# A change to a kernel

A Trainium2 kernel in raw Bass. Each change is traced through the code before it is run; then its result is given, and at the end why.

## The inputs

The reference program's inputs, by name, type and shape:

~~~text
dense_ctx: float32 [2048, 16]
ids: int32 [2048, 40]
tbl_0: float32 [1000, 32]
tbl_1: float32 [12500, 32]
tbl_2: float32 [1250, 32]
tbl_3: float32 [1250, 32]
tbl_4: float32 [12500, 32]
tbl_5: float32 [125000, 32]
tbl_6: float32 [125000, 32]
tbl_7: float32 [125000, 32]
tbl_8: float32 [12500, 32]
tbl_9: float32 [1250, 32]
tbl_10: float32 [1000, 32]
tbl_11: float32 [12500, 32]
tbl_12: float32 [12500, 32]
tbl_13: float32 [12500, 32]
tbl_14: float32 [125000, 32]
tbl_15: float32 [125000, 32]
tbl_16: float32 [1250, 32]
tbl_17: float32 [125000, 32]
tbl_18: float32 [12500, 32]
tbl_19: float32 [12500, 32]
tbl_20: float32 [12500, 32]
tbl_21: float32 [12500, 32]
tbl_22: float32 [1250, 32]
tbl_23: float32 [1250, 32]
tbl_24: float32 [1000, 32]
tbl_25: float32 [12500, 32]
tbl_26: float32 [12500, 32]
tbl_27: float32 [1250, 32]
tbl_28: float32 [1250, 32]
tbl_29: float32 [12500, 32]
tbl_30: float32 [1000, 32]
tbl_31: float32 [12500, 32]
tbl_32: float32 [12500, 32]
tbl_33: float32 [12500, 32]
tbl_34: float32 [1000, 32]
tbl_35: float32 [12500, 32]
tbl_36: float32 [1250, 32]
tbl_37: float32 [1250, 32]
tbl_38: float32 [1000, 32]
tbl_39: float32 [1000, 32]
W_top1: float32 [796, 512]
b_top1: float32 [512]
W_top2: float32 [512, 256]
b_top2: float32 [256]
W_top3: float32 [256, 1]
L0_rec_bilinear_matrices: float32 [780, 32, 32]
~~~

## The kernel

This version passes the check below. Parts that the changes do not touch are left out, as marked.

~~~python
import numpy as np
import concourse.bass as bass
import concourse.mybir as mybir
from contextlib import ExitStack
F32 = mybir.dt.float32
F16 = mybir.dt.float16
BF16 = mybir.dt.bfloat16
I32 = mybir.dt.int32
ALU = mybir.AluOpType
ACT = mybir.ActivationFunctionType
P = 128
FIELDS, DIM = 40, 32
BATCH, DENSE = 2048, 16
H1, H2 = 512, 256
CF = P // DIM
CHUNKS = FIELDS // CF
PAIRS = FIELDS * (FIELDS - 1) // 2
ROWS = [512, 512, 512, 512]
OFF = [sum(ROWS[:o]) for o in range(len(ROWS))]
BLOCKS = len(ROWS)
# ... lines 21 to 34 stand in the diff
assert NU % UPT < UPT and NU % UPT and DENSE == CF * CF
# ... lines 36 to 51 stand in the diff
assert len(SLOT) == NU
CYCLES, FIRST_CYCLE = [], []
for _o in range(BLOCKS):
    _k = 0
    FIRST_CYCLE.append(len(CYCLES))
# ... lines 57 to 63 stand in the diff
G = len(CYCLES)
FIRST_CYCLE.append(G)
# ... lines 66 to 80 stand in the diff
        _j = max(CF * _lo, _i + 1)
        if _j < CF * _hi + CF:
            W1_LOADS.append((_t, DIM * (_i - CF * _a) + CF * _slot + _j - CF * _lo, pair(_i, _j), CF * _hi + CF - _j))
    if _lo == _a:
        for _r, _q, _p in back_pairs(_a):
            W1_LOADS.append((_t, DIM * _r + CF * _slot + _q, _p, 1))
for _r in range(CF):
    W1_LOADS.append((ZT - 1, DIM * _r + CF * DENSE_SLOT, PAIRS + CF * _r, CF))
MLP_LOADS = len(W1_LOADS) + 4
KC, KP = 10, 125
GROUPS = [[36, 37, 38, 39], [0, 2, 3], [24, 9, 22, 23], [28, 30, 27]]
LOOKED = [f for fs in GROUPS for f in fs]
# ... lines 93 to 100 stand in the diff
    return [f for f in range(CF) if not any(CF * a + f in GROUPS[q] for q in looks_of(o, a))]
GATHERED = {(o, c): gathered_fields(o, a) for o in range(BLOCKS) for c, a in enumerate(CHUNK_OF_STEP)}
def pieces(fields):
    found = []
    for f in fields:
        J, q = f // CF, f % CF
        if found and found[-1][0] == J and found[-1][2] == q and found[-1][1] != 1:
            found[-1] = (J, found[-1][1], q + 1)
        else:
            found.append((J, q, q + 1))
    return found
RINGED = CHUNK_OF_STEP[1:-1]
MLP_DEPTH = [ZT] * (H1 // P) + [H1 // P] * (H2 // P) + [H2 // P]
# ... lines 114 to 124 stand in the diff
    for job in jobs:
# ... lines 126 to 132 stand in the diff
            done += weight[job]
    assert at < last
def mlp_jobs(o, js=range(RESULTS)):
    return [("mlp", o, j) for j in js]
def place_at(job, counts):
    JOBS.append(job)
    i = 0
    for g, n in counts:
# ... lines 141 to 156 stand in the diff
JOB_PARTS = {job: depth(job) for job in JOBS}
LOOK_ORDER = [job[1:] for job in JOBS if job[0] == "look"]
LOOK_PART = {(o, q, k): n * KC + k for n, (o, q) in enumerate(LOOK_ORDER) for k in range(KC)}
assert all(LOOK_ORDER.index((o, q)) >= 0 for q in range(len(GROUPS)) for o in range(FIRST_LOOK[q], BLOCKS))
SPLIT = {q: n for n, q in enumerate(SPLIT_ORDER)}
TURN_AT = {g: [] for g in range(-2, G)}
for _o in range(BLOCKS):
    for _c in range(CHUNKS):
        if GATHERED[(_o, _c)]:
            TURN_AT[max(-2, CYCLE_OF[(_o, FIRST_UNIT[_c])] - (3 if _o else 2))].append((_o, _c))
# ... lines 167 to 182 stand in the diff
    at = o + GATHER_ORDER[o].index((c, f)) / len(GATHER_ORDER[o]) - LEAD
    b = int(at)
    return int(FIRST_CYCLE[b] + (at - b) * (FIRST_CYCLE[b + 1] - FIRST_CYCLE[b])) if at > 0 else 0
DUE = {(o, c, f): due(o, c, f) for o in range(BLOCKS) for c, f in GATHER_ORDER[o]}
assert all(at + 6 <= g or at == 0 for (o, c, f), at in DUE.items() for g in TURN_AT if (o, c) in TURN_AT[g])
BURST = 4
U_SLOTS = 3
U_USERS = []
for _g in range(-2, G):
    if 0 <= _g + 1 < G:
        U_USERS += [("half", _g + 1, 0), ("half", _g + 1, 1)]
# ... lines 194 to 200 stand in the diff
def spread_hots():
# ... lines 202 to 211 stand in the diff
def x_slot(o, J):
    return (o * len(RINGED) + RINGED.index(J)) % X_SLOTS
def turned_with(slot, n):
    return sum((ROWS[o] // P) * len(GATHERED[(o, c)]) for o, c in TURNS[:n + 1] if TURN[(o, c)] % R_SLOTS == slot)
def dlrm_tower(nc, dense_ctx, ids, tables, W_top1, b_top1, W_top2, b_top2, W_top3, bil, out):
    with ExitStack() as ctx:
        def sb(name, shape, dt=F32):
            return ctx.enter_context(nc.sbuf_tensor(name, shape, dt))
        def ps(name, shape):
# ... lines 221 to 224 left out
        idx = sb("idx", [P, BATCH // P, FIELDS], I32)
        idx_h = sb("idx_h", [P, BATCH // P, NL], F16)
        ident_h = sb("ident_h", [P, P], F16)
        idx_wide = [sb(f"idx_wide{n}", [KP, CF, NB], F16) for n in range(2)]
        row_of = sb("row_of", [P, KC])
        row_of_i = sb("row_of_i", [P, KC], I32)
        tabs = sb("tabs", [P, NL, 3, KC * DIM], BF16)
        ones = sb("ones", [KP, ONES, CF, NB], BF16)
        rows = sb("rows", [P, R_SLOTS, SUBS, CF, DIM])
        x_T = sb("x_T", [P, X_SLOTS, NB])
        x_look = sb("x_look", [P, 3, NB])
        x_twin = sb("x_twin", [P, 2, NB])
        W = sb("W", [P, W_COLS])
        prod = sb("prod", [P, P_SLOTS, 2, NB])
        z = sb("z", [P, Z_SLOTS, NB])
        W1 = sb("W1", [P, ZT, H1])
        W2 = sb("W2", [P, H1 // P, H2])
        W3 = sb("W3", [P, H2 // P])
        b1 = sb("b1", [P, H1 // P])
        b2 = sb("b2", [P, H2 // P])
        h1 = sb("h1", [P, H1 // P, NB])
        h2 = sb("h2", [P, H2 // P, NB])
        prods = prod[:].rearrange("p s r n -> p (s r n)")
# ... lines 248 to 256 stand in the diff
        y = h2[0:1, 0, :]
        dense = sb("dense", [P, SUBS, CF, DIM])
        ident = sb("ident", [P, P])
        select = sb("select", [P, 2 * DIM - CF])
        idx_rows = nc.dram_tensor("idx_rows", (NL, BATCH), F16).ap()
        U = ps("U", [P, 2 * U_SLOTS, NB])
        bank_z = ps("bank_z", [P, NB])
        misc = ps("misc", [P, NB])
        ids_loaded, ids_rest_loaded = sem("ids_loaded"), sem("ids_rest_loaded")
        W_zeroed, stage_zeroed, W1_zeroed = sem("W_zeroed"), sem("stage_zeroed"), sem("W1_zeroed")
        select_zeroed, constants, rows_zeroed = sem("select_zeroed"), sem("constants"), sem("rows_zeroed")
        ident_made, row_of_made = sem("ident_made"), sem("row_of_made")
        tabs_landed = [sem(f"tabs_landed{q}") for q in range(len(GROUPS))]
        hi_split, rest_made, mid_split, mid_rest_made, low_split = (
            sem("hi_split"), sem("rest_made"), sem("mid_split"), sem("mid_rest_made"), sem("low_split"))
        idx_h_made, idx_h_rest_made, idx_T_full, idx_T_made = sem("idx_h_made"), sem("idx_h_rest_made"), sem("idx_T_full"), sem("idx_T_made")
        ident_h_made, wide_full, wide_made = sem("ident_h_made"), sem("wide_full"), sem("wide_made")
        idx_stored = sem("idx_stored")
# ... lines 275 to 280 left out
        W_landed = [sem(f"W_landed{c}") for c in range(CHUNKS)]
# ... lines 282 to 286 left out
        dense_loaded = sem("dense_loaded")
        block = ctx.enter_context(nc.Block())
        def load_tab(queue, q, f):
            queue.dma_start(stage[q][0:VOCAB[f] // KC, GROUPS[q].index(f), :],
                            tables[f].rearrange("(p k) d -> p (k d)", k=KC)).then_inc(tabs_landed[q], 16)
        def group_cols(q):
            at = LOOKED.index(GROUPS[q][0])
            return slice(at, at + len(GROUPS[q]))
        def tab_cols(h):
# ... lines 296 to 331 stand in the diff
                    sp.wait_ge(ones_made, (n - 1) * KC)
                sp.dma_start(idx_wide[n % 2][:, 0:len(GROUPS[q]), 0:ROWS[o]],
                             idx_rows[group_cols(q), OFF[o]:OFF[o] + ROWS[o]].partition_broadcast(KP)
                             ).then_inc(wide_landed[n % 2], 16)
            def load_dense(o):
                if o:
                    sp.wait_ge(summed, FIRST_CYCLE[o])
                for t in range(ROWS[o] // P):
                    sp.dma_start(dense[:, t, :, CF * DENSE_SLOT:],
                                 dense_ctx[OFF[o] + t * P:OFF[o] + t * P + P, :].rearrange("p (r s) -> p r s", s=CF)
                                 ).then_inc(dense_loaded, 16)
            def store_y(o):
                sp.wait_ge(misc_kept, JOB[("mlp", o, RESULTS - 1)] + 1)
                sp.dma_start(out[OFF[o]:OFF[o] + ROWS[o], :].rearrange("n o -> o n"), y[0:1, 0:ROWS[o]]
                             ).then_inc(y_stored, 16)
            load_tab(sp, 0, 36)
            load_tab(sp, 0, 37)
            sp.wait_ge(stage_zeroed, 1)
# ... lines 350 to 394 stand in the diff
            sp.wait_ge(y_stored, 16 * BLOCKS)
        @block.gpsimd
        def _(pool):
            nc.gpsimd.memset(ident[:], 0.0).then_inc(ident_made, 1)
            nc.gpsimd.iota(row_of_i[:], pattern=[[1, KC]], base=0, channel_multiplier=KC).then_inc(row_of_made, 1)
            pool.wait_ge(ident_made, 1)
            nc.gpsimd.affine_select(out=ident[:], in_=ident[:], compare_op=ALU.not_equal, fill=1.0, base=0,
                                    pattern=[[-1, P]], channel_multiplier=1).then_inc(ident_made, 1)
# ... lines 403 to 410 stand in the diff
                    field = CF * CHUNK_OF_STEP[c] + f
                    if DUE[(o, c, f)]:
                        pool.wait_ge(summed, DUE[(o, c, f)])
                    if n == FIRST_TURN[1] and f == GATHERED[(o, c)][0]:
                        pool.wait_ge(ids_rest_loaded, 16)
                    for t in range(ROWS[o] // P):
                        nc.gpsimd.indirect_dma_start(
                            out=rows[:, n % R_SLOTS, t, f, :], out_offset=None, in_=tables[field][:, :],
                            in_offset=bass.IndirectOffsetOnAxis(
# ... lines 420 to 422 left out
                        if sum(begun) % BURST == 0:
                            pool.wait_ge(gathered[n % R_SLOTS], 16 * begun[n % R_SLOTS])
        @block.scalar
        def _(act):
            def split_hi(q):
                fs = group_cols(q)
                act.wait_ge(tabs_landed[q], 16 * len(GROUPS[q]))
                for h in range(2):
                    nc.scalar.activation(tabs[0:KP, fs, 0, tab_cols(h)], stage[q][0:KP, :, tab_cols(h)], ACT.Copy
                                         ).then_inc(hi_split, 1)
            def split_mid(q):
                fs = group_cols(q)
                for h in range(2):
                    act.wait_ge(rest_made, 2 * SPLIT[q] + h + 1)
                    nc.scalar.activation(tabs[0:KP, fs, 1, tab_cols(h)], rest[q][0:KP, :, tab_cols(h)], ACT.Copy
                                         ).then_inc(mid_split, 1)
            def keep_z(o, t):
                act.wait_ge(summed, CYCLE_OF[(o, min(NU, t * UPT + UPT) - 1)] + 1)
# ... lines 441 to 447 left out
                nc.scalar.activation(z[:, at % Z_SLOTS, 0:ROWS[o]], bank_z[:, 0:ROWS[o]], ACT.Copy
                                     ).then_inc(z_kept, 1)
            def keep_turn(o, c):
                n, N = TURN[(o, c)], ROWS[o]
                at = 2 * (U_USE[("turn", o, c)] % U_SLOTS)
                J = CHUNK_OF_STEP[c]
                if free_of(o, J):
                    act.wait_ge(multiplied, free_of(o, J))
                act.wait_ge(turned, n + 1)
                for _, lo, hi in pieces([CF * J + f for f in GATHERED[(o, c)]]):
                    last = nc.scalar.activation(x_of(o, J)[lo * DIM:hi * DIM, :], U[lo * DIM:hi * DIM, at, 0:N],
                                                ACT.Copy)
                last.then_inc(turn_kept, 1)
            def keep_look(o, q):
                act.wait_ge(ones_used, LOOK_PART[(o, q, KC - 1)] + 1)
                for J, lo, hi in pieces(GROUPS[q]):
                    if free_of(o, J):
                        act.wait_ge(multiplied, free_of(o, J))
                    last = nc.scalar.activation(x_of(o, J)[lo * DIM:hi * DIM, :], misc[lo * DIM:hi * DIM, 0:ROWS[o]],
                                                ACT.Copy)
                last.then_inc(misc_kept, 1)
            def wait_kept(o, J):
                c = CHUNK_OF_STEP.index(J)
                if GATHERED[(o, c)]:
                    act.wait_ge(turn_kept, TURN[(o, c)] + 1)
                for q in looks_of(o, J):
                    act.wait_ge(misc_kept, JOB[("look", o, q)] + 1)
            def copy_twin(n):
                (o, a), N = TWINS[n], ROWS[TWINS[n][0]]
                if n:
                    act.wait_ge(multiplied, 2 * (TWIN_CYCLE[n - 1] + 1))
                wait_kept(o, a + 1)
                for r in range(CF):
                    nc.scalar.activation(x_twin[r * DIM:(r + 1) * DIM, 1, 0:N],
                                         x_of(o, a + 1)[(CF - 1 - r) * DIM:(CF - r) * DIM, :], ACT.Copy)
                for r in range(2):
                    nc.scalar.activation(x_twin[r * DIM:(r + 1) * DIM, 0, 0:N],
                                         x_of(o, a + 1)[(CF - 1 - r) * DIM:(CF - r) * DIM, :], ACT.Copy)
            def mix_twin(n):
                (o, a), N = TWINS[n], ROWS[TWINS[n][0]]
                wait_kept(o, a)
                nc.scalar.activation(x_twin[2 * DIM:, 0, 0:N], x_of(o, a)[2 * DIM:, :], ACT.Copy
                                     ).then_inc(twin_copied, 1)
            def keep_mlp(o, j, bank):
                N = ROWS[o]
                act.wait_ge(mlp_full, o * RESULTS + j + 1)
                if j < H1 // P:
                    done = nc.scalar.activation(h1[:, j, 0:N], bank[:, 0:N], ACT.Relu, bias=b1[:, j:j + 1])
                elif j < RESULTS - 1:
# ... lines 497 to 499 left out
                    done = nc.scalar.activation(h2[:, m, 0:N], bank[:, 0:N], ACT.Relu, bias=b2[:, m:m + 1])
                else:
                    done = nc.scalar.activation(y[0:1, 0:N], bank[0:1, 0:N], ACT.Copy)
                done.then_inc(misc_kept, 1)
            act.wait_ge(wide_full, 1)
            nc.scalar.activation(idx_wide[0][:], U[0:KP, 2:2 + CF, :], ACT.Copy).then_inc(wide_made, 1)
            nc.scalar.activation(dense[:].rearrange("p t r d -> p t (r d)"),
                                 ident[:].unsqueeze(1).to_broadcast([P, SUBS, P]), ACT.Copy, scale=0.0)
            nc.scalar.activation(W1[:].rearrange("p t n -> p (t n)").rearrange("p (b n) -> p b n", n=P),
                                 ident[:].unsqueeze(1).to_broadcast([P, ZT * H1 // P, P]), ACT.Copy, scale=0.0
                                 ).then_inc(W1_zeroed, 1)
            split_hi(0)
            split_mid(0)
            act.wait_ge(idx_T_full, 1)
            nc.scalar.activation(idx_T, U[0:NL, 0:BATCH // NB, :].rearrange("p b n -> p (b n)"), ACT.Copy
# ... lines 515 to 527 stand in the diff
                        split_hi(q)
                    if g == at + 1:
                        split_mid(q)
                if g >= 1:
                    o, ks = CYCLES[g - 1]
                    if ks[-1] % UPT == UPT - 1 or ks[-1] == NU - 1:
                        keep_z(o, ks[-1] // UPT)
                if g == G:
                    break
                for kind, o, j, i in MISC_AT.get(g, []):
                    if i == JOB_PARTS[(kind, o, j)] - 1:
                        if kind == "look":
                            keep_look(o, j)
                        else:
                            keep_mlp(o, j, misc)
# ... lines 543 to 556 stand in the diff
            nc.vector.memset(stage[1][3 * DIM:, 0:1, :], 0.0).then_inc(stage_zeroed, 1)
            dve.wait_ge(ident_made, 2)
# ... lines 559 to 566 stand in the diff
                for at, f, n in runs:
                    last = nc.vector.tensor_copy(idx_h[:, t0:t1, at:at + n], idx[:, t0:t1, f:f + n])
                return last
            dve.wait_ge(ids_loaded, 16)
            to_half(0, ROWS[0] // P, beside[:1]).then_inc(idx_h_made, 1)
            for a in range(0, CHUNKS, 2):
                zero = nc.vector.memset(W[:, w_col(a, a):w_col(a, a) + P], 0.0)
            zero.then_inc(W_zeroed, 1)
            def split_rest(q):
                fs = group_cols(q)
                for h in range(2):
                    dve.wait_ge(hi_split, 2 * SPLIT[q] + h + 1)
                    nc.vector.tensor_tensor(rest[q][0:KP, :, tab_cols(h)], stage[q][0:KP, :, tab_cols(h)],
                                            tabs[0:KP, fs, 0, tab_cols(h)], ALU.subtract).then_inc(rest_made, 1)
            def split_low(q):
                fs = group_cols(q)
                for h in range(2):
                    dve.wait_ge(mid_split, 2 * SPLIT[q] + h + 1)
                    nc.vector.tensor_tensor(tabs[0:KP, fs, 2, tab_cols(h)], rest[q][0:KP, :, tab_cols(h)],
                                            tabs[0:KP, fs, 1, tab_cols(h)], ALU.subtract).then_inc(low_split, 1)
            def one_hot(o, q, k):
                N, fs = ROWS[o], GROUPS[q]
                n, job = LOOK_PART[(o, q, k)], LOOK_ORDER.index((o, q))
                if k == 0:
                    if job == 0:
                        dve.wait_ge(wide_made, 1)
                    else:
                        dve.wait_ge(wide_landed[job % 2], 16 * ((job + 1) // 2))
                if n >= ONES:
                    dve.wait_ge(ones_used, n - ONES + 1)
                nc.vector.tensor_scalar(ones[:, n % ONES, 0:len(fs), 0:N], idx_wide[job % 2][:, 0:len(fs), 0:N],
                                        row_of[0:KP, k:k + 1], None, ALU.is_equal).then_inc(ones_made, 1)
            def multiply(g, h):
                o, ks = CYCLES[g]
                N = ROWS[o]
# ... lines 602 to 606 left out
                Js = [UNITS[k][1] for k in ks]
                m = 0
                while m < len(ks):
                    n = 1
                    if UNITS[ks[m]][0] == Js[m]:
                        if h == 0:
                            nc.vector.tensor_tensor(to[:, 0, m * N:(m + 1) * N], U[:, at, m * N:(m + 1) * N],
                                                    x_of(o, Js[m]), ALU.mult)
                            last = nc.vector.tensor_tensor(to[:, 1, m * N:(m + 1) * N],
                                                           U[:, at + 1, m * N:(m + 1) * N],
                                                           x_twin[:, 0, 0:N], ALU.mult)
                        else:
                            last = nc.vector.tensor_tensor(to[:, :, m * N:(m + 1) * N],
                                                           U[:, at:at + 2, m * N:(m + 1) * N],
                                                           x_twin[:, :, 0:N], ALU.mult)
                    else:
                        while (m + n < len(ks) and UNITS[ks[m + n]][0] != Js[m + n]
                               and Js[m] in RINGED and Js[m + n] in RINGED
# ... lines 625 to 630 left out
                        last = nc.vector.tensor_tensor(
# ... lines 632 to 635 left out
                last.then_inc(multiplied, 1)
            dve.wait_ge(row_of_f_made, 1)
            for k in range(ONES):
                one_hot(0, 0, k)
            dve.wait_ge(ids_rest_loaded, 16)
            to_half(ROWS[0] // P, BATCH // P, beside[:1])
            to_half(0, BATCH // P, beside[1:]).then_inc(idx_h_rest_made, 1)
            split_rest(0)
            split_low(0)
# ... lines 645 to 660 stand in the diff
                last = nc.vector.memset(select[s * DIM:(s + 1) * DIM, at:at + 1], 1.0)
            last.then_inc(constants, 1)
            for g in range(-2, G):
# ... lines 664 to 676 stand in the diff
                N, fs = ROWS[o], GROUPS[q]
                n, job = LOOK_PART[(o, q, k)], JOB[("look", o, q)]
                if k == 0 and job:
                    pe.wait_ge(misc_kept, job)
                if o == FIRST_LOOK[q] and k % (KC // 2) == 0:
                    pe.wait_ge(low_split, 2 * SPLIT[q] + k // (KC // 2) + 1)
                pe.wait_ge(ones_made, n + 1)
                for part in range(3):
                    for s, field in enumerate(fs):
                        f = field % CF
                        last = nc.tensor.matmul(misc[f * DIM:(f + 1) * DIM, 0:N],
                                                tabs[0:KP, LOOKED.index(field), part, k * DIM:(k + 1) * DIM],
                                                ones[:, n % ONES, s, 0:N],
                                                start=(k == 0 and part == 0), stop=(k == KC - 1 and part == 2),
                                                skip_group_check=True)
                last.then_inc(ones_used, 1)
# ... lines 693 to 701 left out
            def turn(o, c):
                n = TURN[(o, c)]
                at = wait_U(("turn", o, c))
                pe.wait_ge(gathered[n % R_SLOTS], 16 * turned_with(n % R_SLOTS, n))
                for t in range(ROWS[o] // P):
                    last = nc.tensor.transpose(U[:, at, t * P:(t + 1) * P],
                                               rows[:, n % R_SLOTS, t].rearrange("p f d -> p (f d)"), ident[:])
                last.then_inc(turned, 1)
# ... lines 710 to 724 stand in the diff
                        at_W = w_col(a, UNITS[k][1])
                        if h == 0 and UNITS[k] == (a, a):
                            pe.wait_ge(twin_copied, TWINS.index((o, a)) + 1)
                        for r in (2 * h, 2 * h + 1):
                            row = slice(r * DIM, (r + 1) * DIM)
                            if UNITS[k] != (a, a):
                                last = nc.tensor.matmul(U[:, at + r % 2, m * N:(m + 1) * N], W[row, at_W:at_W + P],
                                                        x_of(o, a)[row, :], start=True, stop=True,
                                                        skip_group_check=True)
                                continue
                            for side in range(2):
                                own = side == 0 and r == 0 or side == 1 and r < CF - 1
                                x = x_of(o, a)[row, :] if own else x_twin[row, 1, 0:N]
                                last = nc.tensor.matmul(U[side * P // 2:(side + 1) * P // 2, at + r % 2,
                                                          m * N:(m + 1) * N],
                                                        W[row, at_W + side * P // 2:at_W + (side + 1) * P // 2], x,
                                                        start=True, stop=True, skip_group_check=True)
                    last.then_inc(U_made, 1)
            def sum_up(g):
                o, ks = CYCLES[g]
                N, t = ROWS[o], ks[0] // UPT
                if ks[0] % UPT == 0 and g:
                    pe.wait_ge(z_kept, o * ZT + t)
                pe.wait_ge(multiplied, 2 * g + 2)
                for m, k in enumerate(ks):
                    slot = SLOT[UNITS[k]]
                    sel = select[:, CF * (UPT - 1 - slot):CF * (UPT - 1 - slot) + DIM]
                    for r in range(CF):
                        last = nc.tensor.matmul(bank_z[r * DIM:(r + 1) * DIM, 0:N], sel,
                                                prod[:, (2 * g + r // 2) % P_SLOTS, r % 2, m * N:(m + 1) * N],
                                                start=(k == t * UPT), stop=(k % UPT == UPT - 1),
                                                skip_group_check=True)
                if ks[-1] == NU - 1:
                    pe.wait_ge(dense_loaded, 16 * sum(ROWS[:o + 1]) // P)
                    for h in range(N // P):
                        for r in range(CF):
                            last = nc.tensor.matmul(bank_z[r * DIM:(r + 1) * DIM, h * P:(h + 1) * P],
                                                    dense[:, h, r, :], ident[:], start=False, stop=True,
                                                    skip_group_check=True)
                last.then_inc(summed, 1)
            def mlp(o, j, t, bank):
                N, depth = ROWS[o], MLP_DEPTH[j]
# ... lines 767 to 777 left out
                last = nc.tensor.matmul(res, lhs, rhs, start=(t == 0), stop=(t == depth - 1), skip_group_check=True)
                if t == depth - 1:
                    last.then_inc(mlp_full, 1)
                elif j == H1 // P - 1:
                    last.then_inc(z_read, 1)
            pe.wait_ge(ident_h_made, 1)
            pe.wait_ge(idx_h_made, 1)
            for s in range(CF):
                for t in range(ROWS[0] // P):
                    last = nc.tensor.matmul(U[0:KP, 2 + s, t * P:(t + 1) * P],
                                            idx_h[:, t, s:s + 1].to_broadcast([P, KP]), ident_h[:],
                                            start=True, stop=True, skip_group_check=True)
            last.then_inc(wide_full, 1)
            for t in range(BATCH // P):
                if t == 0:
                    pe.wait_ge(idx_h_rest_made, 1)
                    pe.wait_ge(wide_made, 1)
# ... lines 795 to 801 stand in the diff
            pe.wait_ge(idx_T_made, 1)
            for g in range(-2, G):
                if 0 <= g + 1 < G:
                    project(g + 1)
                if g >= 1:
                    sum_up(g - 1)
                for kind, o, j, i in MISC_AT.get(g, []):
                    if kind == "look":
                        look(o, j, i)
# ... lines 811 to 816 left out
            o, n = BLOCKS - 1, JOB[("mlp", BLOCKS - 1, 0)]
# ... lines 818 to 833 left out
def kernel(**inputs):
# ... lines 835 to 838 left out
    for name, value in inputs.items():
# ... lines 840 to 843 left out
    dlrm_tower(nc, args["dense_ctx"], args["ids"], [args[f"tbl_{f}"] for f in range(FIELDS)], args["W_top1"],
# ... lines 845 to 847 left out
~~~

## The check

Each version is built for the chip and then run in the instruction-level simulator with its race detector on. The run must end, and the outputs must be finite and agree with the reference within bounds. A version can fail by a data race, a semaphore race, a deadlock, NaN or inf, wrong values, a read of memory that it has not written, or a refusal by the build. The simulator fills memory that was never written with NaN and refuses most reads of bytes that still belong to an earlier tile.

## Change 1, to the kernel above

~~~diff
--- before.py
+++ after.py
@@ -21,14 +21,24 @@
 NB = max(ROWS)
 SUBS = NB // P
 assert sum(ROWS) == BATCH
-CHUNK_OF_STEP = [CHUNKS - 1 - c for c in range(CHUNKS)]
-def units_of(a):
-    twin = [(a, a)] if a % 2 == 0 else []
-    across = [(a, J) for J in range(CHUNKS - 1, a, -1)]
-    return across + twin if a else twin + across
-UNITS = [u for a in CHUNK_OF_STEP for u in units_of(a)]
+CHUNK_OF_STEP = [9, 0, 7, 6, 5, 2, 8, 4, 3, 1]
+FIRST, LAST = CHUNK_OF_STEP[0], CHUNK_OF_STEP[-1]
+assert sorted(CHUNK_OF_STEP) == list(range(CHUNKS))
+def units_of_step(c):
+    new, old = CHUNK_OF_STEP[c], CHUNK_OF_STEP[:c]
+    beside = new + 1 if new % 2 == 0 else new - 1
+    across = [(min(new, J), max(new, J)) for J in old]
+    twin = [(min(new, beside),) * 2] if beside in old else []
+    if c < CHUNKS - 1:
+        return across[:len(old) // 2] + twin + across[len(old) // 2:]
+    return twin + across[1:] + across[:1]
+UNITS = [u for c in range(CHUNKS) for u in units_of_step(c)]
+STEP_OF_UNIT = [c for c in range(CHUNKS) for _ in units_of_step(c)]
 NU = len(UNITS)
-FIRST_UNIT = {c: UNITS.index(units_of(a)[0]) for c, a in enumerate(CHUNK_OF_STEP) if units_of(a)}
+FIRST_UNIT = {c: STEP_OF_UNIT.index(c) for c in range(1, CHUNKS)}
+def touched(unit):
+    return (unit[0], unit[0] + 1) if unit[0] == unit[1] else unit
+LAST_UNIT = {J: max(k for k, u in enumerate(UNITS) if J in touched(u)) for J in range(CHUNKS)}
 UPT = 8
 ZT = (NU + UPT - 1) // UPT
 DENSE_SLOT = UPT - 1
@@ -36,16 +46,12 @@
 def slot_runs():
     runs = []
     for t in range(ZT):
-        ks = range(t * UPT, min(NU, (t + 1) * UPT))
-        for a in CHUNK_OF_STEP:
-            js = [UNITS[k][1] for k in ks if UNITS[k][0] == a]
-            first = min([k for k in ks if UNITS[k][0] == a], default=0) - t * UPT
-            if a in js:
-                runs.append((t, a, a, a, first))
-                js.remove(a)
-                first += 1
-            if js:
-                runs.append((t, a, min(js), max(js), first))
+        units = sorted(UNITS[t * UPT:(t + 1) * UPT])
+        for slot, (a, J) in enumerate(units):
+            if slot and J != a and J - 1 != a and units[slot - 1] == (a, J - 1):
+                runs[-1][3] = J
+            else:
+                runs.append([t, a, J, J, slot])
     return runs
 RUNS = slot_runs()
 SLOT = {(a, J): slot + J - lo for _, a, lo, hi, slot in RUNS for J in range(lo, hi + 1)}
@@ -57,7 +63,7 @@
     while _k < NU:
         _ks = [_k]
         while (len(_ks) * ROWS[_o] < NB and _ks[-1] + 1 < NU and (_ks[-1] + 1) % UPT
-               and UNITS[_ks[-1] + 1][0] == UNITS[_k][0]):
+               and UNITS[_ks[-1] + 1][0] == UNITS[_k][0] and STEP_OF_UNIT[_ks[-1] + 1] == STEP_OF_UNIT[_k]):
             _ks.append(_ks[-1] + 1)
         CYCLES.append((_o, _ks))
         _k += len(_ks)
@@ -66,15 +72,31 @@
 CYCLE_OF = {(o, k): g for g, (o, ks) in enumerate(CYCLES) for k in ks}
 def pair(i, j):
     return i * (FIELDS - 1) - i * (i - 1) // 2 + (j - i - 1)
-W_WIDTH = [P * len(units_of(a)) for a in CHUNK_OF_STEP]
-W_START = [sum(W_WIDTH[:c]) for c in range(CHUNKS)]
-W_COLS = sum(W_WIDTH)
+W_UNITS = [u for c in range(CHUNKS) for u in sorted(units_of_step(c))]
+W_COLS = P * NU
 def w_col(a, J):
-    return W_START[CHUNK_OF_STEP.index(a)] + P * (J - a - (a % 2))
+    return P * W_UNITS.index((a, J))
 def back_pairs(a):
     return [(CF - 1 - f, CF - 1 - g, pair(CF * (a + 1) + f, CF * (a + 1) + g))
             for f in range(CF) for g in range(f + 1, CF)]
-W_LOADS = [0 if a == CHUNKS - 1 else CF + (len(back_pairs(a)) if a % 2 == 0 else 0) for a in CHUNK_OF_STEP]
+def w_loads(c):
+    runs = []
+    for a, J in sorted(units_of_step(c)):
+        if runs and runs[-1][0] == a and runs[-1][2] == J - 1:
+            runs[-1][2] = J
+        else:
+            runs.append([a, J, J])
+    loads = []
+    for a, lo, hi in runs:
+        for r in range(CF):
+            i = CF * a + r
+            j = max(CF * lo, i + 1)
+            if j < CF * hi + CF:
+                loads.append((r, w_col(a, lo) + (j - CF * lo) * DIM, pair(i, j), CF * hi + CF - j))
+        if lo == a:
+            loads += [(r, w_col(a, a) + q * DIM, p, 1) for r, q, p in back_pairs(a)]
+    return loads
+W_LOADS = [w_loads(c) for c in range(CHUNKS)]
 W1_LOADS = []
 for _t, _a, _lo, _hi, _slot in RUNS:
     for _i in range(CF * _a, CF * _a + CF):
@@ -93,8 +115,8 @@
 VOCAB = {36: 1250, 37: 1250, 38: 1000, 39: 1000, 0: 1000, 2: 1250, 3: 1250, 24: 1000, 9: 1250, 22: 1250, 23: 1250,
          28: 1250, 30: 1000, 27: 1250}
 FIRST_LOOK = [0, 0, 0, 0]
-SPLIT_ORDER = [0, 3, 2, 1]
-SPLIT_AT = {1: 2}
+SPLIT_ORDER = [0, 1, 3, 2]
+SPLIT_AT = {2: -1}
 def looks_of(o, J):
     return [q for q, fs in enumerate(GROUPS) if o >= FIRST_LOOK[q] and any(f // CF == J for f in fs)]
 def gathered_fields(o, a):
@@ -114,11 +136,11 @@
 RESULTS = len(MLP_DEPTH)
 ONES = 5
 LOOKS_AT_ONCE = 4
-JOBS = [("look", 0, 0), ("look", 0, 3)]
+JOBS = [("look", 0, 0), ("look", 0, 1)]
 MISC_AT = {g: [] for g in range(-1, G)}
 def depth(job):
     return KC if job[0] == "look" else MLP_DEPTH[job[2]]
-def place(jobs, first, last, spare=0):
+def place(jobs, first, last):
     weight = {job: 3 * NB if job[0] == "look" else 4 * ROWS[job[1]] for job in jobs}
     total = sum(weight[job] * depth(job) for job in jobs)
     done, at = 0, first - 1
@@ -126,7 +148,7 @@
         JOBS.append(job)
         at += 1
         for i in range(depth(job)):
-            at = max(at, first + done * (last - first - spare) // total)
+            at = max(at, first + done * (last - first) // total)
             while sum(m[0] == "look" for m in MISC_AT[at]) == LOOKS_AT_ONCE:
                 at += 1
             MISC_AT[at].append(job + (i,))
@@ -141,16 +163,17 @@
         MISC_AT[g] += [job + (i + m,) for m in range(n)]
         i += n
     assert i == depth(job)
-place_at(("look", 0, 2), [(-1, 3), (0, 3), (1, 2), (2, 2)])
-place_at(("look", 1, 0), [(3, 3), (4, 3), (5, 2), (6, 2)])
-place_at(("look", 0, 1), [(7, 3), (8, 3), (9, 2), (10, 2)])
-place_at(("look", 1, 3), [(11, 2), (12, 2), (13, 2), (14, 2), (15, 2)])
-place([("look", 1, 2)], 24, FIRST_CYCLE[1])
+place_at(("look", 0, 3), [(-1, 10)])
+place_at(("look", 0, 2), [(0, 5), (1, 5)])
+place([("look", 1, 0)], 3, 10)
+place([("look", 1, 1)], 10, 17)
+place([("look", 1, 3)], 17, 25)
+place([("look", 1, 2)], FIRST_CYCLE[1] - 10, FIRST_CYCLE[1])
 for _o in range(1, BLOCKS):
     _mlp, _next = mlp_jobs(_o - 1), _o + 1 < BLOCKS
-    place(_mlp[:2] + [("look", _o, 1)] + _mlp[2:4] + [("look", _o + 1, 0)] * _next + _mlp[4:]
-          + [("look", _o + 1, 3), ("look", _o + 1, 2)] * _next, FIRST_CYCLE[_o], FIRST_CYCLE[_o + 1] - 1,
-          spare=3 * (_next and ROWS[_o] < NB))
+    place(_mlp[:2] + [("look", _o + 1, 0)] * _next + _mlp[2:3] + [("look", _o + 1, 1)] * _next + _mlp[3:5]
+          + [("look", _o + 1, 3)] * _next + _mlp[5:] + [("look", _o + 1, 2)] * _next,
+          FIRST_CYCLE[_o], FIRST_CYCLE[_o + 1] - 1)
 for _j in range(RESULTS):
     JOBS.append(("mlp", BLOCKS - 1, _j))
 JOB = {job: n for n, job in enumerate(JOBS)}
@@ -167,16 +190,20 @@
 TURNS = [t for g in range(-2, G) for t in TURN_AT[g]]
 TURN = {t: n for n, t in enumerate(TURNS)}
 FIRST_TURN = [min(n for n, t in enumerate(TURNS) if t[0] == o) for o in range(BLOCKS)]
-TWINS = [(o, a) for o in range(BLOCKS) for a in CHUNK_OF_STEP if a % 2 == 0]
+TWINS = [(o, a) for o in range(BLOCKS) for a, J in UNITS if a == J]
 TWIN_CYCLE = [CYCLE_OF[(o, UNITS.index((a, a)))] for o, a in TWINS]
 TWIN_AT = {g: [] for g in range(-2, G)}
 MIX_AT = {g: [] for g in range(-2, G)}
 def turn_cycle(o, J):
     return next((g for g in TURN_AT if (o, CHUNK_OF_STEP.index(J)) in TURN_AT[g]), -2)
+def kept_cycle(o, J):
+    looked = [g for q in looks_of(o, J) for g in MISC_AT if ("look", o, q, KC - 1) in MISC_AT[g]]
+    return max([turn_cycle(o, J)] + looked)
 for _n, (_o, _a) in enumerate(TWINS):
-    _mix = max(turn_cycle(_o, _a), TWIN_CYCLE[_n] - 3)
-    MIX_AT[_mix].append(_n)
-    TWIN_AT[min(_mix, max(turn_cycle(_o, _a + 1), TWIN_CYCLE[_n - 1] + 1 if _n else -2))].append(_n)
+    _copy = max(kept_cycle(_o, _a + 1), TWIN_CYCLE[_n - 1] + 1 if _n else -2)
+    TWIN_AT[_copy].append(_n)
+    MIX_AT[max(_copy, kept_cycle(_o, _a), TWIN_CYCLE[_n] - 3)].append(_n)
+assert all(g < TWIN_CYCLE[n] for g in MIX_AT for n in MIX_AT[g])
 LEAD = 0.8
 GATHER_ORDER = [[(c, f) for oo, c in TURNS if oo == o for f in GATHERED[(o, c)]] for o in range(BLOCKS)]
 def due(o, c, f):
@@ -194,7 +221,7 @@
     U_USERS += [("turn",) + t for t in TURN_AT[_g]]
 U_USE = {user: n for n, user in enumerate(U_USERS)}
 X_SLOTS, R_SLOTS, P_SLOTS, Z_SLOTS = 12, 7, 6, 10
-assert all(sum(m[0] == "look" for m in ms) <= LOOKS_AT_ONCE < ONES for ms in MISC_AT.values())
+assert all(sum(m[0] == "look" for m in ms) <= ONES for g, ms in MISC_AT.items() if g >= 0)
 HOT_USE = {LOOK_PART[m[1:]]: g for g, ms in MISC_AT.items() for m in ms if m[0] == "look"}
 HOT_AT = {g: [] for g in range(-2, G)}
 HOTS_AT_ONCE = 1
@@ -202,10 +229,10 @@
     at = G
     for n in sorted(HOT_USE, reverse=True):
         freed = HOT_USE.get(n - ONES, -2 - 1) + 1
-        at = min(at, HOT_USE[n] - 1)
+        at = max(min(at, HOT_USE[n] - 1), freed - 1)
         while at > freed and len(HOT_AT[at]) >= HOTS_AT_ONCE:
             at -= 1
-        assert freed - 1 <= at
+        assert -2 <= at <= HOT_USE[n]
         HOT_AT[at].insert(0, n)
 spread_hots()
 LOOK_OF_PART = {n: part for part, n in LOOK_PART.items()}
@@ -248,9 +275,10 @@
         spare_z = z[:, ZT:, :].rearrange("p s n -> p (s n)")
         spare_h, spare_h1, spare_W = (t[:].rearrange("p m n -> p (m n)") for t in (h2, h1, W2))
         TABS = [len(fs) * KC * DIM for fs in GROUPS]
-        third = 2 * TABS[0] + TABS[3]
-        stage = [prods[:, 0:TABS[0]], spare_W[:, 0:TABS[1]], spare_h1[:, 0:TABS[2]], prods[:, 2 * TABS[0]:third]]
-        rest = [prods[:, TABS[0]:2 * TABS[0]], spare_z[:, 0:TABS[1]], spare_z[:, 0:TABS[2]],
+        second = 2 * TABS[0] + TABS[1]
+        third = second + TABS[1]
+        stage = [prods[:, 0:TABS[0]], prods[:, 2 * TABS[0]:second], spare_h1[:, 0:TABS[2]], spare_W[:, 0:TABS[3]]]
+        rest = [prods[:, TABS[0]:2 * TABS[0]], prods[:, second:third], spare_z[:, 0:TABS[2]],
                 prods[:, third:third + TABS[3]]]
         stage, rest = ([t.rearrange("p (f n) -> p f n", n=KC * DIM) for t in ts] for ts in (stage, rest))
         idx_T = h2[:].rearrange("p m n -> p (m n)")[0:NL, :].bitcast(F16)[:, 0:BATCH]
@@ -296,36 +324,26 @@
             return slice(h * KC // 2 * DIM, (h + 1) * KC // 2 * DIM)
         def last_use(n):
             o, i = divmod(n, len(RINGED))
-            return 2 * (CYCLE_OF[(o, UNITS.index((0, RINGED[i])))] + 1)
+            return 2 * (CYCLE_OF[(o, LAST_UNIT[RINGED[i]])] + 1)
         def x_of(o, J):
             if J in RINGED:
                 return x_T[:, x_slot(o, J), 0:ROWS[o]]
-            return x_look[:, o % 2 if J else 2, 0:ROWS[o]]
+            return x_look[:, o % 2 if J == FIRST else 2, 0:ROWS[o]]
         def free_of(o, J):
             if J in RINGED:
                 n = o * len(RINGED) + RINGED.index(J) - X_SLOTS
                 return last_use(n) if n >= 0 else 0
-            if J == 0:
+            if J == LAST:
                 return 2 * FIRST_CYCLE[o]
-            return 2 * (CYCLE_OF[(o - 2, UNITS.index((0, J)))] + 1) if o > 1 else 0
+            return 2 * (CYCLE_OF[(o - 2, LAST_UNIT[J])] + 1) if o > 1 else 0
         @block.sync
         def _(sp):
             tiles = ids.rearrange("(t p) f -> p t f", p=P)
             sp.dma_start(idx[:, 0:ROWS[0] // P, :], tiles[:, 0:ROWS[0] // P, :]).then_inc(ids_loaded, 16)
             def load_W(c):
-                a = CHUNK_OF_STEP[c]
-                for r in range(CF):
-                    i = CF * a + r
-                    first = i + 1 if a % 2 == 0 else CF * a + CF
-                    at = w_col(a, a) + (r + 1) * DIM if a % 2 == 0 else w_col(a, a + 1)
-                    if first < FIELDS:
-                        sp.dma_start(W[r * DIM:(r + 1) * DIM, at:W_START[c] + W_WIDTH[c]
-                                       ].rearrange("d (j e) -> d j e", e=DIM),
-                                     bil[pair(i, first):pair(i, FIELDS - 1) + 1].rearrange("j d e -> d j e")
-                                     ).then_inc(W_landed[c], 16)
-                for r, q, p in back_pairs(a) if a % 2 == 0 else []:
-                    at = w_col(a, a) + q * DIM
-                    sp.dma_start(W[r * DIM:(r + 1) * DIM, at:at + DIM], bil[p]).then_inc(W_landed[c], 16)
+                for r, at, p, m in W_LOADS[c]:
+                    sp.dma_start(W[r * DIM:(r + 1) * DIM, at:at + m * DIM].rearrange("d (j e) -> d j e", e=DIM),
+                                 bil[p:p + m].rearrange("j d e -> d j e")).then_inc(W_landed[c], 16)
             def load_wide(o, q):
                 n = LOOK_ORDER.index((o, q))
                 if n > 1:
@@ -350,45 +368,46 @@
             load_tab(sp, 0, 38)
             load_tab(sp, 0, 39)
             sp.dma_start(idx[:, ROWS[0] // P:, :], tiles[:, ROWS[0] // P:, :]).then_inc(ids_rest_loaded, 16)
+            for f in GROUPS[1]:
+                load_tab(sp, 1, f)
+            sp.wait_ge(W_zeroed, 1)
+            load_W(1)
             for f in GROUPS[3]:
                 load_tab(sp, 3, f)
-            sp.wait_ge(W_zeroed, 1)
-            load_W(1)
+            sp.wait_ge(idx_stored, 16)
+            load_wide(0, 1)
+            load_W(2)
             for f in GROUPS[2]:
                 load_tab(sp, 2, f)
-            sp.wait_ge(idx_stored, 16)
             load_wide(0, 3)
-            load_W(2)
+            load_W(3)
             load_wide(0, 2)
-            for f in GROUPS[1]:
-                load_tab(sp, 1, f)
-            load_W(3)
+            load_W(4)
             load_wide(1, 0)
-            load_W(4)
-            load_wide(0, 1)
+            load_W(5)
             sp.wait_ge(W1_zeroed, 1)
             load_dense(0)
-            load_W(5)
+            load_wide(1, 1)
             load_W(6)
+            load_W(7)
             load_wide(1, 3)
-            for c in range(7, CHUNKS):
+            for c in range(8, CHUNKS):
                 load_W(c)
             for t, row, at, m in W1_LOADS[:len(W1_LOADS) // 2]:
                 sp.dma_start(W1[row:row + m, t, :], W_top1[at:at + m, :]).then_inc(mlp_loaded, 16)
             load_wide(1, 2)
             for t, row, at, m in W1_LOADS[len(W1_LOADS) // 2:]:
                 sp.dma_start(W1[row:row + m, t, :], W_top1[at:at + m, :]).then_inc(mlp_loaded, 16)
-            sp.wait_ge(rest_made, 2 * SPLIT[1] + 2)
+            sp.wait_ge(rest_made, 2 * SPLIT[3] + 2)
             sp.dma_start(W2[:], W_top2.rearrange("(m p) n -> p m n", p=P)).then_inc(mlp_loaded, 16)
             with nc.allow_non_contiguous_dma(reason="biases and output column, a few values"):
                 sp.dma_start(W3[:], W_top3.rearrange("(m p) o -> p (m o)", p=P)).then_inc(mlp_loaded, 16)
                 sp.dma_start(b1[:], b_top1.rearrange("(m p) -> p m", p=P)).then_inc(mlp_loaded, 16)
                 sp.dma_start(b2[:], b_top2.rearrange("(m p) -> p m", p=P)).then_inc(mlp_loaded, 16)
             for o in range(1, BLOCKS):
-                load_wide(o, 1)
                 load_dense(o)
                 if o + 1 < BLOCKS:
-                    for q in (0, 3, 2):
+                    for q in (0, 1, 3, 2):
                         load_wide(o + 1, q)
                 store_y(o - 1)
             store_y(BLOCKS - 1)
@@ -403,8 +422,8 @@
             pool.wait_ge(ids_loaded, 16)
             begun = [0] * R_SLOTS
             for n, (o, c) in enumerate(TURNS):
-                if n == 1:
-                    pool.wait_ge(rows_zeroed, 1)
+                if n < 2:
+                    pool.wait_ge(rows_zeroed, n + 1)
                 if n >= R_SLOTS:
                     pool.wait_ge(turned, n - R_SLOTS + 1)
                 for f in GATHERED[(o, c)]:
@@ -515,13 +534,12 @@
                                  ).then_inc(idx_T_made, 1)
             act.wait_ge(idx_T_made, 1)
             act.dma_start(idx_rows[:, :], idx_T).then_inc(idx_stored, 16)
+            split_hi(1)
+            split_mid(1)
+            keep_look(0, 0)
             split_hi(3)
             split_mid(3)
-            keep_look(0, 0)
-            copy_twin(0)
-            split_hi(2)
-            split_mid(2)
-            keep_look(0, 3)
+            keep_look(0, 1)
             for g in range(-2, G + 1):
                 for q, at in SPLIT_AT.items():
                     if g == at - 1:
@@ -543,14 +561,14 @@
                 for o, c in TURN_AT[g]:
                     keep_turn(o, c)
                 for n in TWIN_AT[g]:
-                    if n:
-                        copy_twin(n)
+                    copy_twin(n)
                 for n in MIX_AT[g]:
                     mix_twin(n)
             for j in range(RESULTS):
                 keep_mlp(BLOCKS - 1, j, misc if j == 0 else U[:, j - 1, :])
         @block.vector
         def _(dve):
+            nc.vector.memset(rows[:, 0:1], 0.0).then_inc(rows_zeroed, 1)
             nc.vector.memset(stage[0][3 * DIM:, 2:4, :], 0.0)
             nc.vector.memset(stage[3][3 * DIM:, 1:2, :], 0.0)
             nc.vector.memset(stage[2][3 * DIM:, 0:1, :], 0.0)
@@ -559,8 +577,7 @@
             nc.vector.tensor_copy(ident_h[:], ident[:]).then_inc(ident_h_made, 1)
             dve.wait_ge(row_of_made, 1)
             nc.vector.tensor_copy(row_of[:], row_of_i[:]).then_inc(row_of_f_made, 1)
-            nc.vector.memset(rows[:, 1:4], 0.0)
-            nc.vector.memset(rows[:, 6:7], 0.0).then_inc(rows_zeroed, 1)
+            nc.vector.memset(rows[:, 1:5], 0.0).then_inc(rows_zeroed, 1)
             beside = [(LOOKED.index(f), f, n) for f, n in ((36, 4), (0, 1), (2, 2), (24, 1), (9, 1), (22, 2), (28, 1),
                                                            (30, 1), (27, 1))]
             def to_half(t0, t1, runs):
@@ -645,16 +662,16 @@
             for k in range(ONES, KC):
                 one_hot(0, 0, k)
                 if k == ONES + 1:
-                    split_rest(3)
+                    split_rest(1)
                 if k == ONES + 3:
-                    split_low(3)
+                    split_low(1)
             nc.vector.memset(select[:], 0.0).then_inc(select_zeroed, 1)
             for k in range(KC):
-                one_hot(0, 3, k)
+                one_hot(0, 1, k)
                 if k == ONES:
-                    split_rest(2)
+                    split_rest(3)
                 if k == ONES + 2:
-                    split_low(2)
+                    split_low(3)
             dve.wait_ge(select_zeroed, 1)
             for s in range(CF):
                 at = CF * (UPT - 1) + s
@@ -664,13 +681,13 @@
                 if g >= 0:
                     multiply(g, 0)
                     multiply(g, 1)
+                for n in HOT_AT[g]:
+                    one_hot(*LOOK_OF_PART[n])
                 for q, at in SPLIT_AT.items():
                     if g == at:
                         split_rest(q)
                     if g == at + 1:
                         split_low(q)
-                for n in HOT_AT[g]:
-                    one_hot(*LOOK_OF_PART[n])
         @block.tensor
         def _(pe):
             def look(o, q, k):
@@ -710,15 +727,15 @@
             def project(g):
                 o, ks = CYCLES[g]
                 N, a = ROWS[o], UNITS[ks[0]][0]
-                c = CHUNK_OF_STEP.index(a)
+                c = STEP_OF_UNIT[ks[0]]
                 if ks[0] == FIRST_UNIT[c]:
                     if GATHERED[(o, c)]:
                         pe.wait_ge(turn_kept, TURN[(o, c)] + 1)
-                    for J in [a, CHUNKS - 1] if c == 1 else [a]:
+                    for J in CHUNK_OF_STEP[:2] if c == 1 else CHUNK_OF_STEP[c:c + 1]:
                         for q in looks_of(o, J):
                             pe.wait_ge(misc_kept, JOB[("look", o, q)] + 1)
                     if o == 0:
-                        pe.wait_ge(W_landed[c], 16 * W_LOADS[c])
+                        pe.wait_ge(W_landed[c], 16 * len(W_LOADS[c]))
                 for h in range(2):
                     at = wait_U(("half", g, h))
                     for m, k in enumerate(ks):
@@ -795,7 +812,7 @@
                 last = nc.tensor.matmul(U[0:NL, t // SUBS, t % SUBS * P:(t % SUBS + 1) * P], idx_h[:, t, :], ident_h[:],
                                         start=True, stop=True, skip_group_check=True)
             last.then_inc(idx_T_full, 1)
-            for q in (0, 3):
+            for q in (0, 1):
                 for k in range(KC):
                     look(0, q, k)
             pe.wait_ge(constants, 1)
~~~

### Trace

1. Inventory, in diff order.
 - Unit order: `CHUNK_OF_STEP`, `units_of_step`, `STEP_OF_UNIT`, `LAST_UNIT`. It touches W columns, select slots and project's waits.
 - `slot_runs`, cycle grouping, `w_col`, `w_loads`: W, W1 and W_landed.
 - `SPLIT_ORDER`, `SPLIT_AT`: hi/rest/mid/low_split counts.
 - `JOBS`, `place`, `place_at`: the misc bank, misc_kept, and ones slots.
 - Twins: `kept_cycle`, MIX_AT, TWIN_AT, x_twin.
 - `spread_hots` and the assert on looks per cycle: HOT_AT, ones, ones_used.
 - Stage and rest locations: prod, W2, h1, spare z.
 - `last_use`, `x_of`, `free_of`: x_T, x_look.
 - SP load order: W, tabs, idx_wide.
 - Pool `rows_zeroed` and the vector memsets of rows.
 - ACT prelude order; every twin now copied in the loop.
 - DVE prelude order; the HOT_AT loop moved ahead of the splits.
 - PE `project` waits; prelude looks (0, 1).

2. Units. Steps give 0,1,2,4,4,5,7,8,9,10 units, so NU = 50 and ZT = 7. UNITS[0] = (0,9), 1 = (7,9), 3 = (6,9), 4 = (6,6), 7 = (5,9), 11 = (2,9), 16 = (8,9), 40 = (0,0), 49 = (1,9). With every ROWS equal to 512 = NB, each cycle holds one unit; G = 200 and FIRST_CYCLE = 0, 50, 100, 150, 200. Does project read an x that nobody awaited? A unit of step c touches the new chunk and older ones. `if ks[0] == FIRST_UNIT[c]:` waits for the new chunk, and step 1 waits for `CHUNK_OF_STEP[:2]`, so earlier waits in PE's program cover the old chunks. Closed.

3. Storage of the splits. TABS = 1280, 960, 1280, 960. In prod, second = 2560 + 960 = 3520 and third = 4480, and the last piece ends at 5440, within 6*2*512 = 6144. stage[2] needs 1280 of h1's 2048; stage[3] needs 960 of W2's 1024; rest[2] needs 1280 of the 3*512 = 1536 spare z columns. The W2 load waits `rest_made, 2 * SPLIT[3] + 2`, the last reader of stage[3]. No overlap.

4. Rows zeroing. Partially gathered chunks in block 0 are 0, 7, 6, 5 and 2, which are turns 0 to 4 in slots 0 to 4. The memsets cover `rows[:, 0:1]` and `rows[:, 1:5]`, and Pool waits 1 then 2. The first read of every unfilled field finds zeros.

5. Twins of block 0. (6,6), cycle 4: copy at -1 (look (0,3) ends at -1), mix at 1. (8,8), cycle 19: copy 5, mix 16. (4,4), cycle 26: copy 20, mix 23. (2,2), cycle 35: copy 29, mix 32. (0,0), cycle 40: copy 38, mix 38. All lie at least two iterations before the twin's project cycle plus one, so the assert `g < TWIN_CYCLE[n]` holds and PE is not asked ahead of ACT here.

6. Job placement. LOOK_ORDER begins (0,0), (0,1), (0,3), (0,2), (1,0). Parts are n = 10*index + k. Parts 0 to 19 are the prelude. Look (0,3), parts 20 to 29, is all at g = -1. Look (0,2), parts 30 to 34, is at g = 0 and 35 to 39 at g = 1. Look (1,0), parts 40 to 49, is at 3,3,4,5,5,6,7,7,8,9. Are looks in time for project? Chunk 7 is first projected as cycle 1, in PE iteration 0, and look (0,3) ends in iteration -1. Chunk 6 is cycle 3, iteration 2, and look (0,2) ends in iteration 1. Closed.

7. spread_hots by hand, descending n.
 - n = 39: HOT_USE 1, n-5 = 34 has use 0, so freed = 1. `at = max(min(at, HOT_USE[n] - 1), freed - 1)` gives max(0, 0) = 0. `while at > freed` does not run. The same holds for 38 to 35 (n-5 = 33 to 30, all use 0). HOT_AT[0] = 35..39.
 - n = 34 to 30: use 0, freed = 0, at = max(-1, -1) = -1.
 - n = 29 to 25: use -1, freed = 0, at = max(-2, -1) = -1.
 - n = 24 to 20: n-5 not in HOT_USE, at = -2.
 The assert `-2 <= at <= HOT_USE[n]` passes for these, so it does not stop the build.

8. DVE prelude and g = -2, -1. one_hot(0,1,k) uses parts 10 to 19; part 15 waits ones_used 11, and PE's look (0,1,0) waits low_split 3, made by split_low(1) before that. Look (0,1)'s misc_kept 1 comes from keep_look(0,0), after split_mid(1). split_low(3) brings low_split to 6. In g = -2, parts 20 to 24 wait ones_used 16..20. In g = -1, parts 25 to 34 wait 21..30, supplied by look (0,3) in PE iteration -1, which needs low_split 5 and 6, both made. split_rest(2) then needs hi_split 7 and 8, from ACT at g = -2. Everything moves up to here.

9. DVE g = 0. SPLIT_AT = {2: -1}, so split_low(2) runs when `g == at + 1`, that is g = 0. The new order is multiply(0), then `for n in HOT_AT[g]:`, then the splits. Can one_hot for part 35 go on? It is `dve.wait_ge(ones_used, n - ONES + 1)` with 35 - 5 + 1 = 31. Looks raise ones_used by one per part, so parts 0 to 29 give 30; the 31st is part 30, look (0,2,0).
 On PE, that part has `if o == FIRST_LOOK[q] and k % (KC // 2) == 0:` with FIRST_LOOK[2] = 0 and k = 0, and waits `low_split, 2 * SPLIT[q] + k // (KC // 2) + 1` = 2*3 + 0 + 1 = 7. Splits 0, 1 and 3 have supplied 6. The seventh comes only from split_low(2), h = 0, which stands behind one_hot 35 in DVE's program.

10. Does another path break the cycle? ACT in iteration 0 runs split_mid(2) from rest_made, so mid_split is ready, but no engine other than DVE increments low_split, and the only split_low(2) call is this one. The Trainium skill's PSUM page says VectorE's queue is strict FIFO, so the subtract cannot pass the waiting compare. PE, likewise, cannot finish part 30. ones_used stays at 30 and low_split at 6 for any timing.

11. Remaining places. SP waits in load_wide use ones_made 10, 20 and 30, all reached before the stall. free_of with `LAST_UNIT` names the last cycle touching a chunk, twins included through `touched`. The bodies of wait_U and multiply's opening waits are left out; they cannot raise low_split, so they do not alter step 9.

12. Weighing. One fault was found, and it is certain on every schedule: in iteration 0, DVE waits for look part 30 while that part waits for split_low(2) behind it. Block 0 never gets past its first cycles, so no output is produced. No earlier race or unwritten read turned up in the traced prelude. The forecast is a deadlock.

Verdict before the run: it deadlocks (chance of passing: 4 in 100).

### Result

The version deadlocked.

~~~text
DeadlockException: Deadlock detected!
simulate(): machine quiescent with 21 timeline(s) still parked — deadlock:
  core 0 I-138: parked on SemWait { wait: SyncWait { sync_type: semaphore, id: 130, ant_name: Some("ones_made"), wait_mode: sem_ge_imm, wait_value: Some(40), wait_reg: None }, receive_overhead_ns: 0 }
  core 0 I-1973: parked on SemWait { wait: SyncWait { sync_type: semaphore, id: 131, ant_name: Some("ones_used"), wait_mode: sem_ge_imm, wait_value: Some(40), wait_reg: None }, receive_overhead_ns: 8 }
  core 0 I-2622: parked on SemWait { wait: SyncWait { sync_type: semaphore, id: 131, ant_name: Some("ones_used"), wait_mode: sem_ge_imm, wait_value: Some(31), wait_reg: None }, receive_overhead_ns: 7 }
[cut]
~~~

## Trying a fix

Step 9 found this fault. `ones_used` 31 is DVE's wait for part 35, `ones_used` 40 is `keep_look(0, 2)`, and `ones_made` 40 is `load_wide(1, 1)`. The message is cut before any `low_split` wait. A repair can put `split_low(2)` ahead of part 35.

~~~diff
--- before.py
+++ after.py
@@ -682,6 +682,4 @@
                     multiply(g, 0)
                     multiply(g, 1)
-                for n in HOT_AT[g]:
-                    one_hot(*LOOK_OF_PART[n])
                 for q, at in SPLIT_AT.items():
                     if g == at:
@@ -689,4 +687,6 @@
                     if g == at + 1:
                         split_low(q)
+                for n in HOT_AT[g]:
+                    one_hot(*LOOK_OF_PART[n])
         @block.tensor
         def _(pe):
~~~

In iteration 0 `split_low(2)` needs only `mid_split` 7 and 8, which ACT makes from `split_rest(2)` of iteration -1. It then raises `low_split` to 8, PE runs parts 30 to 34, and parts 35 to 39 follow. In iteration -1 `split_rest(2)` now precedes parts 25 to 34, but its `hi_split` 7 and 8 need none of them. No count or address changes. The remaining risk is a later fault in the new order, hidden so far by the stall. Chance of passing: 85 in 100.

The patched version passed the check.

The run confirms that moving both splits ahead of the `one_hot` loop clears the stall; the patched version was not run on a chip. It cures the fault by order and loosens no wait. It gives up the change's order of compares before splits. It also puts `split_rest(2)` ahead of parts 25 to 34 in iteration -1, which this fault did not ask for. No other printed place needs the same mending.

## Why change 1 failed

The rule: in an in-order engine, a wait must not stand ahead of the work that its own release needs. It follows from the printed waits and from the Trainium skill's statement that VectorE's queue is strict FIFO.

Before the change, the vector loop ran the splits ahead of `for n in HOT_AT[g]:`, and `SPLIT_AT = {1: 2}` put `split_low(1)` in iteration 3, while look (0,1) began in iteration 7. The patched version has the first protection again.

On a chip. The failing version would hang there too (not run): the wait cycle is in the code itself.

The trace in hindsight. The forecast of the trace was right. Step 9 decided it.

Step 11's list of `load_wide` waits, 10, 20 and 30, is incomplete. `load_wide(1, 1)` waits for 40, and the vector engine stalls with `ones_made` at 35, so SP parks there as a consequence of the same cycle. Its remark on left-out lines stands: they cannot raise `low_split`.

To carry over. When a change leaves a step behind a wait on the same in-order engine, follow that wait to the work that releases it, here the look that frees the ring slot, and check that this work does not need the step still queued behind the wait.
